# Four adjacency tiles skip the transposed DRAM copy and are re-read raw into a reserved SBUF slot, then transposed by the Vector engine in quarters

A Trainium2 kernel in raw Bass, reviewed for correctness before it was run.

## The reference

~~~python
import numpy as np
import jax
import jax.numpy as jnp
def _softmax(x, axis=-1):
    return jax.nn.softmax(x, axis=axis)
def _gelu(x):
    return jax.nn.gelu(x, approximate=True)
def _silu(x):
    return jax.nn.silu(x)
def _sigmoid(x):
    return jax.nn.sigmoid(x)
def _layernorm(x, axis=-1, eps=1e-05):
    m = jnp.mean(x, axis=axis, keepdims=True)
    v = jnp.var(x, axis=axis, keepdims=True)
    return (x - m) / jnp.sqrt(v + eps)
def _scatter_add(tgt, idx, src, axis=0):
    return tgt.at[idx].add(src)
def _segment_sum(src, seg, n):
    return jax.ops.segment_sum(src, seg, n)
kernel_name = 'mk_adj_preln_d4_adj_r2_98d958'
def setup_inputs(seed: int=0):
    np.random.seed(seed)
    _w = jnp.asarray
    def _rec_inputs():
        import jax
        import jax.numpy as jnp
        _gk = jax.random.key(seed)
        x = 0.0001732 + 1 * jax.random.normal(jax.random.fold_in(_gk, 1), (5120, 64), jnp.float32)
        _a = jax.random.bernoulli(jax.random.fold_in(_gk, 2), 0.0015625, (5120, 5120))
        _af = _a.astype(jnp.float32)
        _af = _af * jax.random.uniform(jax.random.fold_in(_gk, 3), (5120, 5120), jnp.float32, 0.05, 0.02)
        adj = _af
        return (x, adj)
    x, adj = _rec_inputs()
    def _L0_gnn_setup():
        import jax, jax.numpy as jnp
        import numpy as np
        N_USERS = 2048
        N_ITEMS = 3072
        EMB = 64
        LN_EPS = 1e-05
        key = jax.random.key(seed)
        ks = jax.random.split(key, 10)
        N = N_USERS + N_ITEMS
        ego = jax.random.normal(ks[0], (N, EMB), jnp.float32)
        adj = (jax.random.uniform(ks[1], (N, N), jnp.float32) < 0.01).astype(jnp.float32) * 0.02
        xav = float(np.sqrt(6.0 / (EMB + EMB)))
        W_u = jax.random.uniform(ks[2], (EMB, EMB), jnp.float32, -xav, xav)
        W_i = jax.random.uniform(ks[3], (EMB, EMB), jnp.float32, -xav, xav)
        diag_u = jax.random.uniform(ks[4], (N_USERS,), jnp.float32, 0.99, 1.01)
        diag_i = jax.random.uniform(ks[5], (N_ITEMS,), jnp.float32, 0.99, 1.01)
        par_u = jax.random.uniform(ks[6], (2,), jnp.float32, 0.0, 0.99)
        par_i = jax.random.uniform(ks[7], (2,), jnp.float32, 0.0, 0.99)
        ln_gamma = jnp.ones((EMB,), jnp.float32)
        ln_beta = jnp.zeros((EMB,), jnp.float32)
        return {'ego_embeddings': ego, 'adj': adj, 'W_u': W_u, 'diag_u': diag_u, 'par_u': par_u, 'W_i': W_i, 'diag_i': diag_i, 'par_i': par_i, 'ln_gamma': ln_gamma, 'ln_beta': ln_beta}
    _L0_gnn_all = _L0_gnn_setup()
    _L0_gnn_in = {k: v for k, v in _L0_gnn_all.items() if k in ('W_u', 'diag_u', 'par_u', 'W_i', 'diag_i', 'par_i', 'ln_gamma', 'ln_beta')}
    del _L0_gnn_all
    def _L1_gnn_setup():
        import jax, jax.numpy as jnp
        import numpy as np
        N = 8192
        D = 64
        key = jax.random.key(seed)
        kx, ka = jax.random.split(key)
        x = jax.random.normal(kx, (N, D), dtype=jnp.float32)
        adj = jax.random.uniform(ka, (N, N), dtype=jnp.float32)
        return {'x': x, 'adj': adj}
    _L1_gnn_all = _L1_gnn_setup()
    _L1_gnn_in = {k: v for k, v in _L1_gnn_all.items() if k in ()}
    del _L1_gnn_all
    def _L2_gnn_setup():
        import jax, jax.numpy as jnp
        import numpy as np
        N, F_IN, F_OUT, K = (8192, 64, 64, 3)
        key = jax.random.key(seed)
        k1, k2, k3, k4 = jax.random.split(key, 4)
        x = jax.random.normal(k1, (N, F_IN), dtype=jnp.float32)
        L_tilde = jax.random.normal(k2, (N, N), dtype=jnp.float32) / np.float32(np.sqrt(N))
        stdv = 1.0 / np.sqrt(F_OUT)
        weights = jax.random.uniform(k3, (K + 1, F_IN, F_OUT), dtype=jnp.float32, minval=-stdv, maxval=stdv)
        bias = jax.random.uniform(k4, (F_OUT,), dtype=jnp.float32, minval=-stdv, maxval=stdv)
        return {'x': x, 'L_tilde': L_tilde, 'weights': weights, 'bias': bias}
    _L2_gnn_all = _L2_gnn_setup()
    _L2_gnn_in = {k: v for k, v in _L2_gnn_all.items() if k in ('weights', 'bias')}
    del _L2_gnn_all
    def _L3_gnn_setup():
        import jax, jax.numpy as jnp
        import numpy as np
        N = 5000
        DIN = 64
        DOUT = 64
        key = jax.random.key(seed)
        kx, ka, kw = jax.random.split(key, 3)
        x = jax.random.normal(kx, (N, DIN), dtype=jnp.float32)
        u = jax.random.uniform(ka, (N, N), dtype=jnp.float32)
        adj = (u < 0.01).astype(jnp.float32)
        adj = jnp.maximum(adj, adj.T) * (1.0 - jnp.eye(N, dtype=jnp.float32))
        W = jax.random.normal(kw, (DIN, DOUT), dtype=jnp.float32) * (1.0 / np.sqrt(DIN))
        b = jnp.zeros((DOUT,), dtype=jnp.float32)
        return {'x': x, 'adj_matrix': adj, 'W': W, 'b': b}
    _L3_gnn_all = _L3_gnn_setup()
    _L3_gnn_in = {k: v for k, v in _L3_gnn_all.items() if k in ('W', 'b')}
    del _L3_gnn_all
    return {'x': x, 'adj': adj, 'L0_gnn_W_u': _L0_gnn_in['W_u'], 'L0_gnn_diag_u': _L0_gnn_in['diag_u'], 'L0_gnn_par_u': _L0_gnn_in['par_u'], 'L0_gnn_W_i': _L0_gnn_in['W_i'], 'L0_gnn_diag_i': _L0_gnn_in['diag_i'], 'L0_gnn_par_i': _L0_gnn_in['par_i'], 'L0_gnn_ln_gamma': _L0_gnn_in['ln_gamma'], 'L0_gnn_ln_beta': _L0_gnn_in['ln_beta'], 'L2_gnn_weights': _L2_gnn_in['weights'], 'L2_gnn_bias': _L2_gnn_in['bias'], 'L3_gnn_W': _L3_gnn_in['W'], 'L3_gnn_b': _L3_gnn_in['b']}
def reference(x, adj, L0_gnn_W_u, L0_gnn_diag_u, L0_gnn_par_u, L0_gnn_W_i, L0_gnn_diag_i, L0_gnn_par_i, L0_gnn_ln_gamma, L0_gnn_ln_beta, L2_gnn_weights, L2_gnn_bias, L3_gnn_W, L3_gnn_b):
    import jax
    import jax.numpy as jnp
    def _L0_gnn_ref(ego_embeddings, adj, W_u, diag_u, par_u, W_i, diag_i, par_i, ln_gamma, ln_beta):
        import jax, jax.numpy as jnp
        import numpy as np
        N_USERS = 2048
        N_ITEMS = 3072
        EMB = 64
        LN_EPS = 1e-05
        nu = diag_u.shape[0]
        res = ego_embeddings
        ego_u = ego_embeddings[:nu]
        ego_i = ego_embeddings[nu:]
        u = par_u[0] * par_u[1] * (diag_u[:, None] * ego_u @ W_u) + ego_u
        i = par_i[0] * par_i[1] * (diag_i[:, None] * ego_i @ W_i) + ego_i
        e = jnp.concatenate([u, i], axis=0)
        h = adj @ (adj.T @ e)
        mu = jnp.mean(h, axis=-1, keepdims=True)
        var = jnp.var(h, axis=-1, keepdims=True)
        out = (h - mu) * jax.lax.rsqrt(var + LN_EPS) * ln_gamma + ln_beta + res
        return out
    def _L1_gnn_ref(x, adj):
        import jax, jax.numpy as jnp
        import numpy as np
        N = 8192
        D = 64
        return jnp.matmul(adj, x)
    def _L2_gnn_ref(x, L_tilde, weights, bias):
        import jax, jax.numpy as jnp
        import numpy as np
        N, F_IN, F_OUT, K = (8192, 64, 64, 3)
        T_prev = x
        out = T_prev @ weights[0]
        T_curr = L_tilde @ x
        out = out + T_curr @ weights[1]
        for k in range(2, K + 1):
            T_next = 2.0 * (L_tilde @ T_curr) - T_prev
            out = out + T_next @ weights[k]
            T_prev, T_curr = (T_curr, T_next)
        return out + bias
    def _L3_gnn_ref(x, adj_matrix, W, b):
        import jax, jax.numpy as jnp
        import numpy as np
        N = 5000
        DIN = 64
        DOUT = 64
        n = adj_matrix.shape[0]
        a = adj_matrix + jnp.eye(n, dtype=adj_matrix.dtype)
        degree = jnp.sum(a, axis=1)
        d_is = jnp.power(degree, -0.5)
        d_is = jnp.where(jnp.isinf(d_is), 0.0, d_is)
        a_norm = d_is[:, None] * a * d_is[None, :]
        h = x @ W + b
        out = jnp.maximum(a_norm @ h, 0.0)
        return out
    h = jnp.maximum(_layernorm(x, axis=-1), 0.0)
    x = x + _L0_gnn_ref(h, adj, L0_gnn_W_u, L0_gnn_diag_u, L0_gnn_par_u, L0_gnn_W_i, L0_gnn_diag_i, L0_gnn_par_i, L0_gnn_ln_gamma, L0_gnn_ln_beta)
    h = jnp.maximum(_layernorm(x, axis=-1), 0.0)
    x = x + _L1_gnn_ref(h, adj)
    h = jnp.maximum(_layernorm(x, axis=-1), 0.0)
    x = x + _L2_gnn_ref(h, adj, L2_gnn_weights, L2_gnn_bias)
    h = jnp.maximum(_layernorm(x, axis=-1), 0.0)
    x = x + _L3_gnn_ref(h, adj, L3_gnn_W, L3_gnn_b)
    return x
_drawn_inputs = setup_inputs
def setup_inputs(seed=0):
    import zlib
    import numpy as np
    out = dict(_drawn_inputs(seed))
    spreads = {'L0_gnn_ln_gamma': (1.0, 0.2), 'L0_gnn_ln_beta': (0.0, 0.1), 'L3_gnn_b': (0.0, 0.292)}
    factors = {'L0_gnn_diag_u': 8.0, 'L0_gnn_diag_i': 8.0}
    for name, (base, spread) in spreads.items():
        noise = np.random.default_rng([zlib.crc32(name.encode()), seed]).standard_normal(out[name].shape)
        drawn = base * np.exp(spread * noise) if base else spread * noise
        out[name] = jnp.asarray(drawn.astype(out[name].dtype))
    for name, factor in factors.items():
        out[name] = (out[name] * factor).astype(out[name].dtype)
    return out
~~~

## The kernel before

This version passed the check below.

Parts that the change does not touch are left out, as marked.

~~~python
import concourse.bass as bass
from concourse import mybir
from contextlib import ExitStack
import numpy as np
F32 = mybir.dt.float32
ALU = mybir.AluOpType
ACT = mybir.ActivationFunctionType
AX = mybir.AxisListType
P = 128
N = 5120
D = 64
U = 2048
B = 512
SUB = B // P
NB = N // B
NT = N // P
ROWS = NB // 2
CH = 2 * SUB
PAIR = 2 * B
COLS = NT // 2
PER_ROW = CH // 2
CHUNKS = 6
GW = CHUNKS * P
NG = -(-N // GW)
CHUNKS_LAST = NT - (NG - 1) * CHUNKS
TURN_BANKS = 4
TURN_EARLY = {3: (0, 6), 5: (1, 6), 8: (2, 2)}
BEGUN = 2
SUMS_WITHIN = {5: 0, 7: 1, 10: 2}
SUMS_AHEAD = 4
X_PARTS = [(0, 2), (2, 5), (5, 10)]
PASSES = 5
MOVED_BANK = 3
VECTOR_FROM, VECTOR_LAST = 2, 0
VECTOR_CHUNKS = 1
EARLY_SLOTS = 1
LATE_SLOTS = 4
SLOTS = EARLY_SLOTS + NB + LATE_SLOTS
KEPT = CHUNKS_LAST // 2
ONCE = SLOTS + KEPT
AT_START = [0] + list(range(EARLY_SLOTS + NB, SLOTS)) + [ONCE] + list(range(EARLY_SLOTS + NB - KEPT, EARLY_SLOTS + NB))
OPEN_BANKS = 5
EPS = 1e-5
SQ = 32
STAGE_WORDS = CHUNKS * PAIR
TILE_WORDS = 2 * PAIR
class Chain:
    def __init__(self, eng, sem):
        self.eng, self.sem, self.n = eng, sem, 0
    def step(self, ins):
        ins.then_inc(self.sem, 1)
        self.n += 1
        self.eng.wait_ge(self.sem, self.n)
LAG = [7, 7, 7, 12]
NORM, MAKE = 3, 4
WEIGH = {0: 7, 3: 5}
READY = [11, 4, 4, 8, None]
WEIGHED = (0, 3)
KEPT_FROM = 12
EARLY_FROM, EARLY_EVERY, EARLY_ROWS = 2, 2, 2
def kept_slot(m, j):
    return SLOTS + j if m == 0 else EARLY_SLOTS + (m - 1) * KEPT + j
class Plan:
    def __init__(self):
        self.tiles = []
        self.step_tile = []
        self.rows = []
        self.row_no, self.end_step, self.ended = {}, {}, {}
        self.duals_in = {}
        self.first_own, self.last_own, self.first_dual, self.last_dual = {}, {}, {}, {}
        ready = {(0, b): 0 for b in range(ROWS)}
        covered = {(p, m): set() for p in range(PASSES) for m in range(ROWS)}
        for p in range(PASSES):
# ... lines 74 to 168 left out
            else:
                until = max(last_dual_step[p, m], self.end_step[p - 1, m]) + 2
            assert free[b][0] <= s, (group, s, free)
            free[b] = (until, group)
        self.loads, self.slot, self.load_no, self.slot_before = [], {}, {}, {}
        empty = [(i - len(AT_START), j, None) for i, j in enumerate(AT_START)]
        for n, (p, m, k, _) in enumerate(self.tiles):
            if p == 0 and k >= COLS - KEPT:
                self.slot[n] = kept_slot(m, k - (COLS - KEPT))
                if m >= 1:
                    empty.append((self.used_no(n), self.slot[n], n))
        loads_of = {}
        for n in range(len(self.tiles)):
            if n not in self.slot:
                place = min(empty, key=lambda x: x[0])
                empty.remove(place)
                _, j, self.slot_before[n] = place
                loads_of[j] = loads_of.get(j, 0) + 1
                self.slot[n], self.load_no[n] = j, loads_of[j]
                self.loads.append(n)
                if j != ONCE:
                    empty.append((self.used_no(n), j, n))
    def early_in_row(self, order, m, left, step, ready, covered):
        p, early, since, taken = PASSES - 1, {}, 0, set()
        if order.index(m) < EARLY_FROM:
            return early
        for after in range(left - 1, 0, -1):
            step, since = step + 1, since + 1
            some = [(row, k) for row in order[:EARLY_ROWS] for k in reversed(range(COLS))
                    if k // PER_ROW < row and k not in covered[p, row] and (row, k) not in taken
                    and ready.get((p, k // PER_ROW), 1 << 30) <= step]
            if some and since >= EARLY_EVERY and (m != order[-1] or after >= READY[p - 1]):
                early[after], step, since = some[0], step + 1, 0
                taken.add(some[0])
        return early
    def used_no(self, n):
        return self.dual_no[n] if n in self.dual_no else self.own_no[n]
    def row_at(self, step, delay, *passes):
        r = self.ended.get(step - delay)
        return [] if r is None or self.rows[r][0] not in passes else [r]
def gnn_stack(nc, x_d, adj_d, wu_d, du_d, pu_d, wi_d, di_d, pi_d, gam_d, bet_d, w2_d, b2_d, w3_d, b3_d, out_d):
    plan = Plan()
    ctx = ExitStack()
    with ctx:
        def sb(name, shape, dt=F32, stack=ctx):
            return stack.enter_context(nc.sbuf_tensor(name, shape, dt))
        def sem(name):
            return ctx.enter_context(nc.semaphore(name))
        adj_t = nc.dram_tensor("adj_t", (ROWS, P, NT * PAIR), F32, kind="Internal").ap()
        staged = sb("staged", [P, 2 * STAGE_WORDS])
        X = sb("X", [P, NT, D])
        E = sb("E", [P, NT, D])
# ... lines 221 to 250 left out
        S = [cen[1][:, i * SUB:(i + 1) * SUB, :] for i in range(2)]
        diag_rows = t_t[0:NT, 0:P]
        over_last = [sb(f"over_last{j}", [P, TILE_WORDS]) for j in range(NB)]
        over_wide = [sb(f"over_wide{j}", [P, TILE_WORDS]) for j in range(EARLY_SLOTS)]
        R = sb("R", [P, NT, D])
        C12 = sb("C12", [P, 2, NT, D])
        feat_t = sb("feat_t", [P, B])
        part = sb("part", [P, ROWS, B])
        over_staged = [staged[:, j * TILE_WORDS:(j + 1) * TILE_WORDS] for j in range(LATE_SLOTS)]
        y_sb = [staged[:, LATE_SLOTS * TILE_WORDS + i * B:LATE_SLOTS * TILE_WORDS + (i + 1) * B] for i in range(2)]
        c12_flat = C12[:, :, :, :].rearrange("p w t d -> p (w t d)")
        over_c12 = [c12_flat[:, j * TILE_WORDS:(j + 1) * TILE_WORDS] for j in range(KEPT)]
        over_y = staged[:, LATE_SLOTS * TILE_WORDS:(LATE_SLOTS + 1) * TILE_WORDS]
        whole = [w[:, :] for w in over_wide + over_last] + over_staged + over_c12 + [over_y]
        out_rows = sq
        C1, C2 = C12[:, 0], C12[:, 1]
        turned = [ctx.enter_context(nc.psum_tensor(f"turned{i}", [P, B], F32)) for i in range(TURN_BANKS)]
        acc = [ctx.enter_context(nc.psum_tensor(f"acc{i}", [P, B], F32)) for i in range(2)]
        t_acc = ctx.enter_context(nc.psum_tensor("t_acc", [P, B], F32))
        t_rows = ctx.enter_context(nc.psum_tensor("t_rows", [P, B], F32))
        aux = [t_acc, t_rows]
        aux_rows = [a[:, :].rearrange("p (a d) -> p a d", d=D) for a in aux]
        open_bank = [acc[1][:, :], acc[0][:, :]] + [turned[i][:, :] for i in range(OPEN_BANKS - 2)]
        weigh_bank = [turned[TURN_BANKS - 1], t_rows]
        feat_bank = t_rows
        weighed = turned[TURN_BANKS - 1][:, :].rearrange("p (a d) -> p a d", d=D)
        y_rows_bank = t_acc
        z_at = (LATE_SLOTS * TILE_WORDS + 2 * B, LATE_SLOTS * TILE_WORDS + 3 * B)
        z_sb = [staged[:, z:z + B] for z in z_at]
        raw_in = [sem(f"raw_in{s}") for s in range(NB)]
        whole_in = [sem(f"whole_in{s}") for s in range(len(whole))]
        stored = [sem(f"stored{s}") for s in range(2)]
        kept_stored = [sem(f"kept_stored{j}") for j in range(2)]
        early_in = sem("early_in")
        late_in = sem("late_in")
        weights_ready = sem("weights_ready")
        x_in = [sem(f"x_in{i}") for i in range(len(X_PARTS))]
        diag_in = sem("diag_in")
        diag_turned = sem("diag_turned")
        diag_ready = sem("diag_ready")
        made = sem("made")
        chunk_turned = sem("chunk_turned")
        chunk_copied = sem("chunk_copied")
        bank_moved = sem("bank_moved")
        vector_turned = sem("vector_turned")
        used = sem("used")
        deg_summed = sem("deg_summed")
        act_summed = sem("act_summed")
        h_added = sem("h_added")
# ... lines 300 to 323 left out
        feat_copied = sem("feat_copied")
        feat_mult = sem("feat_mult")
        mult_read = sem("mult_read")
        weigh_saved = sem("weigh_saved")
        x_ready = sem("x_ready")
        deg_ready = sem("deg_ready")
        dis_ready = sem("dis_ready")
        out_ready = sem("out_ready")
        out_stored = [sem(f"out_stored{i}") for i in range(2)]
        dve_step = sem("dve_step")
        pool_step = sem("pool_step")
        adj_v = adj_d.rearrange("(m a p) k -> p m a k", a=SUB, p=P)
        x_v = x_d.rearrange("(t p) d -> p t d", p=P)
        out_v = out_d.rearrange("(m a p) d -> p m a d", a=CH, p=P)
        FEATURES = [R, E, C2, C1, R]
        UNITS = 2 * ROWS
        END_V = 2 * ROWS + 4
        LN_START = [("start", m) for m in range(NB)]
        LN_H = []
        for m in range(ROWS + 1):
            LN_H += [("h", m)] * (m < ROWS) + [("x", m - 1)] * (m >= 1)
        LN_PASS = [(p, m) for p, m in plan.rows if p in WEIGHED]
        LN_NO = {x: i for i, x in enumerate(LN_START + LN_H + LN_PASS)}
        CENTRED_NO = {x: i for i, x in enumerate([x for x in LN_START + LN_H + LN_PASS if x[0] != "h"])}
        Y_READ_NO = {}
# ... lines 349 to 351 left out
        BY_TENSOR = [r for r, (p, m) in enumerate(plan.rows) if p == 3 or r + 1 == len(plan.rows)]
        BY_VECTOR = [r for r in range(len(plan.rows)) if r not in BY_TENSOR]
        def y_node(r):
            rows = y_rows_bank[:, :] if r in BY_TENSOR else z_sb[r % 2]
            return rows.rearrange("p (a d) -> p a d", d=D)
        def features_no(p, m):
            return m + 1 if p == 0 else ROWS + plan.row_no[p - 1, m] + 1
        def mult_no(r, batch=0):
            q = plan.weigh_no[r]
            return 2 * q + batch + 1 if q < ROWS else ROWS + q + 1
        def read_no(r, batch=0, half=0):
            q = plan.weigh_no[r]
            return 4 * q + 2 * batch + half + 1 if q < ROWS else 3 * ROWS + q + 1
        def wait_loaded(eng, n):
            if n in plan.load_no:
                eng.wait_ge(whole_in[plan.slot[n]], 16 * plan.load_no[n])
        def chunks(g):
            return CHUNKS_LAST if g == NG - 1 else CHUNKS
        def chunk_no(g, u, i):
            return g * (UNITS * CHUNKS) + u * chunks(g) + i
        def unit_no(g, u):
            return g * UNITS + u
        def raw_of(g, m):
            return raw_last[:, m] if g == NG - 1 else raw[:, m]
        def pair_no(g, m):
            return g * ROWS + m
        def staged_pair(g, m):
            i = pair_no(g, m) % 2
            return staged[:, i * STAGE_WORDS:(i + 1) * STAGE_WORDS]
        def turned_into(g, u):
# ... lines 382 to 384 left out
            return staged_pair(g, u // 2)[:, u % 2 * half:(u % 2 + 1) * half]
        def stored_by(g, u):
            if g == NG - 1:
                return kept_stored[u % 2], 16 * (u // 2 + 1)
# ... lines 389 to 396 left out
        PAIRS = [(g, m) for g in range(NG) for m in range(ROWS)]
        TURNS = [(g, m, j) for g, m in PAIRS for j in banks(g, m)]
        TURN_NO = {x: n for n, x in enumerate(TURNS)}
        MOVED_NO = {x: n + 1 for n, x in enumerate(x for x in TURNS if is_moved(*x))}
        COPIED_NO = {x: n + 1 for n, x in enumerate(x for x in TURNS if not is_moved(*x))}
        VECTOR_NO = {x: n + 1 for n, x in enumerate(x for x in PAIRS if by_vector(*x))}
        def last_turn(g, m, u):
            return [j for j in banks(g, m) if u == 1 or j < chunks(g)][-1]
        def wait_turned(eng, g, m):
            eng.wait_ge(chunk_turned, TURN_NO[g, m, banks(g, m)[-1]] + 1)
            if by_vector(g, m):
                eng.wait_ge(vector_turned, VECTOR_NO[g, m])
        def wait_copied(eng, g, m, u=1):
            eng.wait_ge(chunk_copied, COPIED_NO[g, m, last_turn(g, m, u)])
            if (g, m, MOVED_BANK) in MOVED_NO:
                eng.wait_ge(bank_moved, MOVED_NO[g, m, MOVED_BANK])
            if u == 1 and by_vector(g, m):
                eng.wait_ge(vector_turned, VECTOR_NO[g, m])
        def wait_stage_free(eng, g, m):
            p = pair_no(g, m) - 2
            if g < NG - 1 and p >= 0:
                eng.wait_ge(stored[p % 2], 16 * (p // 2 + 1))
                eng.wait_ge(used, 2 * p + 2)
        def sums_of(g, i):
            ahead = [(0, SUMS_AHEAD + 2 * i + j) for j in range(2)] if g == 0 else []
            behind = [(g + 1, 2 * i - 2 + j) for j in range(2)] if i >= 1 else [(g, NB - 2 + j) for j in range(2)]
            return [x for x in ahead if x[1] < NB] + [x for x in behind if 0 < x[0] < NG]
        PAIR_SUMS = [x for g in range(NG) for i in range(ROWS) for x in sums_of(g, i)]
        ACT_SUMS = [x for x in PAIR_SUMS if 0 < x[0] < NG - 1 or x[0] == NG - 1 and x[1] % 2 == 1 and x[1] < NB - 2]
        SUMS = [(0, m) for m in range(SUMS_AHEAD)] + [x for x in PAIR_SUMS if x not in ACT_SUMS]
        SUM_NO = {x: i + 1 for i, x in enumerate(SUMS)}
        ACT_SUM_NO = {x: SUB * (i + 1) for i, x in enumerate(ACT_SUMS)}
        def wait_summed(eng, g, m):
            if (g, m) in SUM_NO:
                eng.wait_ge(deg_summed, SUM_NO[g, m])
            else:
                eng.wait_ge(act_summed, ACT_SUM_NO[g, m])
        def of(m):
            return slice(m * SUB, (m + 1) * SUB)
        def of_pair(m):
            return slice(m * CH, (m + 1) * CH)
        def over_features(v, n=CH):
            return v.unsqueeze(2).broadcast_to([P, n, D])
        def over_nodes(v, n=CH):
            return v[:, :].unsqueeze(1).broadcast_to([P, n, D])
        def every_other(v, batch, odd):
# ... lines 443 to 447 left out
        N_STEPS = plan.steps
        TOTAL_UNITS = NG * UNITS
        block = ctx.enter_context(nc.Block())
        @block.sync
        def _(sp):
            def load_x(i):
                t = slice(X_PARTS[i][0] * SUB, X_PARTS[i][1] * SUB)
                sp.dma_start(X[:, t, :], x_v[:, t, :]).then_inc(x_in[i], 16)
            def load_first(m):
                sp.dma_start(raw[:, m], adj_v[:, m, :, 0:GW]).then_inc(raw_in[m], 16)
            load_x(0)
            sp.dma_start(diag_rows[0:U // P, :], du_d.rearrange("(t p) -> t p", p=P)).then_inc(diag_in, 16)
            sp.dma_start(diag_rows[U // P:NT, :], di_d.rearrange("(t p) -> t p", p=P)).then_inc(diag_in, 16)
            load_x(1)
            load_first(0)
            load_x(2)
            for m in range(1, NB):
                load_first(m)
            def store(g, m):
                wait_copied(sp, g, m)
                at = g * CHUNKS * PAIR
                sp.dma_start(adj_t[m, :, at:at + STAGE_WORDS], staged_pair(g, m)).then_inc(stored_by(g, 2 * m)[0], 16)
            def store_kept(u):
                wait_copied(sp, NG - 1, u // 2, u % 2)
                at = (NG - 1) * CHUNKS * PAIR + u % 2 * TILE_WORDS
                sp.dma_start(adj_t[u // 2, :, at:at + TILE_WORDS], turned_into(NG - 1, u)).then_inc(stored_by(NG - 1, u)[0], 16)
            def load_next(g, m):
                wait_turned(sp, g, m // 2)
                wait_summed(sp, g, m)
                src = adj_v[:, m, :, (g + 1) * GW:(g + 1) * GW + chunks(g + 1) * P]
                sp.dma_start(raw_of(g + 1, m), src).then_inc(raw_in[m], 16)
            def load_turned(n):
                p, m, k, dual = plan.tiles[n]
                j = plan.slot[n]
                sp.dma_start(whole[j], adj_t[m, :, k * TILE_WORDS:(k + 1) * TILE_WORDS]).then_inc(whole_in[j], 16)
            def first_load(n):
                p, m, k, dual = plan.tiles[n]
                g = (2 * k + 1) // CHUNKS
                for u in (2 * m, 2 * m + 1):
                    sp.wait_ge(*stored_by(g, u))
                load_turned(n)
            store(0, 0)
            load_next(0, 0)
            load_next(0, 1)
            for g in range(NG - 1):
                for i in range(ROWS):
                    after = (g, i + 1) if i + 1 < ROWS else (g + 1, 0)
                    if after[0] < NG - 1:
                        load_next(after[0], 2 * after[1])
                        store(*after)
                        load_next(after[0], 2 * after[1] + 1)
            first = iter(plan.loads[:len(AT_START)])
            first_load(next(first))
            sp.wait_ge(*stored_by(NG - 2, UNITS - 3))
            sp.wait_ge(used, unit_no(NG - 2, UNITS - 2))
            for _ in range(STAGE_WORDS // TILE_WORDS):
                first_load(next(first))
            store_kept(0)
            store_kept(1)
            sp.wait_ge(*stored_by(NG - 2, UNITS - 1))
            sp.wait_ge(used, unit_no(NG - 1, 0))
            for _ in range(LATE_SLOTS + 1 - STAGE_WORDS // TILE_WORDS):
                first_load(next(first))
            for u in range(2, UNITS):
                if u == UNITS - 1:
                    wait_turned(sp, NG - 1, u // 2)
                    wait_summed(sp, NG - 1, u)
                    for n in first:
                        first_load(n)
                store_kept(u)
            for u in range(UNITS - 2, UNITS):
                sp.wait_ge(*stored_by(NG - 1, u))
            sp.wait_ge(used, TOTAL_UNITS)
            for n in plan.loads[len(AT_START):]:
                sp.wait_ge(multiplied, plan.used_no(plan.slot_before[n]))
                load_turned(n)
        @block.tensor
        def _(pe):
            def multiply(v, t, tile, count, bank, start, stop):
                for c in range(count):
                    for h in range(2):
                        last = nc.tensor.matmul(bank[h * D:(h + 1) * D, :], v[:, t + c, :],
                                                tile[:, (2 * c + h) * B:(2 * c + h + 1) * B],
                                                start=start and c == 0, stop=stop and c == count - 1)
                return last
            def products_for_t(g, m):
                pe.wait_ge(raw_in[m], g * 16 + 16)
# ... lines 535 to 540 left out
                if m == NB - 1:
                    last.then_inc(t_done, 1)
            def wait_bank(x):
                if x in MOVED_NO:
                    pe.wait_ge(bank_moved, MOVED_NO[x])
                else:
                    pe.wait_ge(chunk_copied, COPIED_NO[x])
            def turn_banks(g, m, some):
                for j in some:
# ... lines 550 to 553 left out
                    for a in range(SUB):
                        b, sub = divmod(2 * a + h, SUB)
                        last = nc.tensor.transpose(turned[n % TURN_BANKS][:, a * P:(a + 1) * P],
                                                   raw_of(g, 2 * m + b)[:, sub, c * P:(c + 1) * P], ident[:, :])
                    last.then_inc(chunk_turned, 1)
            def turn_unit(g, u, some):
                turn_banks(g, u // 2, [u % 2 * chunks(g) + i for i in some if u % 2 * chunks(g) + i in banks(g, u // 2)])
# ... lines 561 to 563 left out
            for m in range(NB + 2):
                if m < NB:
# ... lines 566 to 570 left out
                    for i in range(2):
                        last = nc.tensor.transpose(ego_turning[m % 2][:, i * P:(i + 1) * P],
                                                   S[m % 2][:, 2 * i:2 * i + 2, :].rearrange("p a d -> p (a d)"), ident[:, :])
                    last.then_inc(ego_turned, 1)
                if 1 <= m <= NB:
                    r = m - 1
# ... lines 577 to 581 left out
                    for i in range(2):
                        last = nc.tensor.matmul(ego_product[:, 2 * i:2 * i + 2, :], ego_t[r % 2][:, i * P:(i + 1) * P],
                                                w_in[:, 0 if r * B < U else 1, :], start=True, stop=True)
                    last.then_inc(ego_mult, 1)
                if m >= 2:
                    pe.wait_ge(e_ready, m - 1)
# ... lines 588 to 590 left out
            def turn_t(g):
                pe.wait_ge(t_copied, g + 1)
                for b in range(chunks(g) // 2):
                    last = nc.tensor.transpose(t_rows[:, b * P:(b + 1) * P], t_t[:, b * P:(b + 1) * P], ident[:, :])
                last.then_inc(t_turned, 1)
            def rows_of_h(m):
                pe.wait_ge(h_added, (NG - 1) * ROWS + m + 1)
                if m >= 2:
                    pe.wait_ge(squared, LN_NO["h", m - 2] + 1)
                for a in range(SUB):
                    last = nc.tensor.matmul(aux[m % 2][:, a * P:(a + 1) * P], h_acc[:, m, a * P:(a + 1) * P],
                                            centring[:, :], start=True, stop=True)
                last.then_inc(h_rows, 1)
            def product_for_h(g, u):
                pair = pair_no(g, u // 2)
# ... lines 606 to 649 left out
            for s in range(N_STEPS):
# ... lines 651 to 655 left out
                if n is not None:
# ... lines 657 to 662 left out
                    multiply(FEATURES[p], 2 * k, whole[plan.slot[n]], 2, open_bank[plan.bank["own", p, m]], first, last_one) \
                        .then_inc(multiplied, 1)
                for r in [r for r in plan.row_at(s, 1, *range(PASSES)) if r in BY_TENSOR]:
                    pe.wait_ge(y_saved, r + 1)
                    if r > BY_TENSOR[0]:
                        pe.wait_ge(y_read, Y_READ_NO[BY_TENSOR[BY_TENSOR.index(r) - 1]])
                    for a in range(SUB):
                        last = nc.tensor.transpose(y_rows_bank[:, a * P:(a + 1) * P], y_sb[r % 2][:, a * P:(a + 1) * P],
                                                   ident[:, :])
                    last.then_inc(y_rows, 1)
                for r in [r for p in WEIGHED for r in plan.row_at(s, WEIGH[p], p)]:
                    q = plan.weigh_no[r]
                    pe.wait_ge(source_ready, q + 1)
                    if q >= 1:
                        pe.wait_ge(mult_read, read_no(r) - 1)
                        pe.wait_ge(weigh_saved, 4 * min(q, ROWS))
                    for i in range(SUB):
                        last = nc.tensor.transpose(feat_bank[:, i * P:(i + 1) * P],
                                                   cen[r % 2][:, 2 * i:2 * i + 2, :].rearrange("p a d -> p (a d)"), ident[:, :])
                    last.then_inc(feat_turned, 1)
                for batch in range(2):
                    for r in plan.row_at(s, WEIGH[0] + 1 + batch, 0):
# ... lines 685 to 691 left out
                        for i in range(2):
                            for odd in range(2):
                                rows = slice(odd * D, (odd + 1) * D)
                                nodes = slice((2 * batch + i) * P, (2 * batch + i + 1) * P)
                                last = nc.tensor.matmul(weigh_bank[odd][:, i * 4 * D:(i + 1) * 4 * D], feat_t[rows, nodes],
                                                        w0123[rows, :, :].rearrange("p w d -> p (w d)"), start=True, stop=True)
                        last.then_inc(feat_mult, 1)
                for r in plan.row_at(s, WEIGH[3] + 1, 3):
                    pe.wait_ge(feat_copied, plan.weigh_no[r] + 1)
                    for i in range(SUB):
                        last = nc.tensor.matmul(weighed[:, 2 * i:2 * i + 2, :], feat_t[:, i * P:(i + 1) * P], w3[:, :],
                                                start=True, stop=True)
                    last.then_inc(feat_mult, 1)
                for n in plan.duals_in.get(s, []):
                    p, m, k, _ = plan.tiles[n]
# ... lines 707 to 716 left out
        def _(act):
# ... lines 718 to 817 left out
            def last_group():
                g = NG - 1
                for i in range(ROWS):
                    if i == 0:
                        copy_t(g)
                    for u in (2 * i + 2, 2 * i + 3):
                        if u < UNITS:
                            copy_unit(g, u, range(CHUNKS_LAST))
                        if u == 2:
                            take_t(g)
                            act.wait_ge(*stored_by(NG - 2, UNITS - 1))
                    end_of_layer(2 * i)
                    end_of_layer(2 * i + 1)
# ... lines 831 to 834 left out
            for s in range(N_STEPS):
                if UNITS + s <= END_V:
                    end_of_layer(UNITS + s)
                for p, m in plan.parts_in.get(s, []):
                    act.wait_ge(multiplied, plan.dual_no[plan.last_dual[p, m]])
                    act.wait_ge(y_saved, plan.row_no[p - 1, m] + 1)
                    nc.scalar.activation(part[:, m, :], open_bank[plan.bank["dual", p, m]], ACT.Copy).then_inc(part_saved, 1)
                for r in plan.row_at(s, NORM, *WEIGHED):
                    square(plan.rows[r], cen[r % 2][:, :, :], sq[r % 2][:, :, :])
# ... lines 844 to 865 left out
            for i in range(2):
                act.wait_ge(out_stored[i], 16 * len(range(i, ROWS, 2)))
        @block.vector
        def _(dve):
# ... lines 870 to 875 left out
            def variance(row, squares, t):
                dve.wait_ge(squared, LN_NO[row] + 1)
                chain.step(nc.vector.tensor_reduce(rstd[:, t], squares, AX.X, ALU.add))
                nc.vector.tensor_scalar(rstd[:, t], rstd[:, t], 1.0 / D, EPS, ALU.mult, ALU.add).then_inc(var_ready, 1)
            def relu_norm(row, c, t, out):
                dve.wait_ge(pow_ready, LN_NO[row] + 1)
                return stt(out, c, 0.0, over_features(rstd[:, t], t.stop - t.start), ALU.max, ALU.mult)
            def sum_rows(g, m):
                dve.wait_ge(raw_in[m], g * 16 + 16)
                nc.vector.tensor_reduce(deg_part[:, of(m), g], raw_of(g, m), AX.X, ALU.add).then_inc(deg_summed, 1)
            for i in range(NB + 4):
                for j, (first, _) in enumerate(X_PARTS):
# ... lines 888 to 940 left out
            def move_bank(g, m):
                x = (g, m, MOVED_BANK)
                if x in MOVED_NO:
# ... lines 944 to 946 left out
                    nc.vector.tensor_copy(turned_into(g, 2 * m + u)[:, i * B:(i + 1) * B],
                                          turned[TURN_NO[x] % TURN_BANKS][:, :]).then_inc(bank_moved, 1)
            def turn_chunk(g, m):
                if by_vector(g, m):
# ... lines 951 to 962 left out
                    for q in range(4):
                        for b in range(4):
                            last = nc.vector.transpose(dst[b * SQ:(b + 1) * SQ, :, :, q * SQ:(q + 1) * SQ],
                                                       src[q * SQ:(q + 1) * SQ, :, :, c * P + b * SQ:c * P + (b + 1) * SQ])
                    last.then_inc(vector_turned, 1)
            def group(g):
                for i in range(ROWS):
# ... lines 970 to 988 left out
            last_group()
            dve.wait_ge(deg_summed, len(SUMS))
            dve.wait_ge(act_summed, SUB * len(ACT_SUMS))
            nc.vector.tensor_reduce(dis[:, :], deg_part[:, :, :], AX.X, ALU.add).then_inc(deg_ready, 1)
            def turn_squares(r):
                src = y_sb[r % 2].rearrange("p (a b n) -> p a b n", b=4, n=SQ)
                dst = z_sb[r % 2].rearrange("p (a h e c) -> p a h e c", h=2, e=2, c=SQ)
                for h in range(2):
                    for e in range(2):
                        q = 2 * h + e
                        for b in range(4):
                            last = nc.vector.transpose(dst[b * SQ:(b + 1) * SQ, :, h, e, :],
                                                       src[q * SQ:(q + 1) * SQ, :, b, :])
                last.then_inc(y_squares, 1)
            for s in range(N_STEPS):
                if UNITS + s <= END_V:
                    end_of_layer(UNITS + s)
                for batch in (1, 0):
                    for r in plan.row_at(s, WEIGH[0] + 1 + batch, 0):
                        p, m = plan.rows[r]
                        dve.wait_ge(feat_mult, mult_no(r, batch))
                        e, x = E[:, of_pair(m), :], X[:, of_pair(m), :]
                        for half, odd in enumerate((0, 1)):
                            if half == 1:
                                dve.wait_ge(weigh_saved, read_no(r, batch, 0))
                            ins = nc.vector.tensor_copy(every_other(e, batch, odd), weigh_view(odd)[:, :, 3, :])
                            if (batch, half) == (1, 1):
                                ins.then_inc(rows_ready, 1)
                            v = every_other(x, batch, odd)
                            nc.vector.tensor_tensor(v, weigh_view(odd)[:, :, 0, :], v, ALU.add).then_inc(mult_read, 1)
                        dve.wait_ge(mult_read, read_no(r, batch, 1))
                for r in plan.row_at(s, WEIGH[3] + 1, 3):
                    p, m = plan.rows[r]
                    dve.wait_ge(feat_mult, mult_no(r))
                    f = R[:, of_pair(m), :]
                    nc.vector.tensor_tensor(f, weighed, over_nodes(b3), ALU.add).then_inc(mult_read, 1)
                    dve.wait_ge(mult_read, read_no(r))
                    dve.wait_ge(dis_ready, 1)
                    nc.vector.tensor_tensor(f, f, over_features(dis[:, of_pair(m)]), ALU.mult).then_inc(rows_ready, 1)
                for r in plan.row_at(s, MAKE, *WEIGHED):
                    p, m = plan.rows[r]
# ... lines 1030 to 1035 left out
                for r in plan.row_at(s, 2, *range(PASSES)):
                    p, m = plan.rows[r]
                    x = X[:, of_pair(m), :]
                    if r in BY_TENSOR:
                        dve.wait_ge(y_rows, BY_TENSOR.index(r) + 1)
                    else:
                        dve.wait_ge(y_squares, BY_VECTOR.index(r) + 1)
                    node = y_node(r)
                    if p in WEIGHED:
                        nc.vector.tensor_tensor(x, node, x, ALU.add).then_inc(y_read, 1)
                        dve.wait_ge(y_read, Y_READ_NO[r])
                        centre((p, m), x, of_pair(m), cen[r % 2][:, :, :])
# ... lines 1048 to 1056 left out
                    else:
                        o = cen[r % 2][:, :, :]
                        nc.vector.tensor_tensor(o, node, R[:, of_pair(m), :], ALU.add).then_inc(y_read, 1)
                        dve.wait_ge(y_read, Y_READ_NO[r])
                        chain.step(stt(o, o, 0.0, over_features(dis[:, of_pair(m)]), ALU.max, ALU.mult))
                        if m >= 2:
                            dve.wait_ge(out_stored[m % 2], 16 * (m // 2))
                        nc.vector.tensor_tensor(out_rows[m % 2][:, :, :], o, x, ALU.add).then_inc(out_ready, 1)
                for r in plan.row_at(s, 1, *range(PASSES)):
                    p, m = plan.rows[r]
                    dve.wait_ge(multiplied, plan.own_no[plan.last_own[p, m]])
                    if r - 2 in BY_TENSOR:
                        dve.wait_ge(y_rows, BY_TENSOR.index(r - 2) + 1)
                    bank = open_bank[plan.bank["own", p, m]]
                    if (p, m) in plan.part_no:
                        dve.wait_ge(part_saved, plan.part_no[p, m] + 1)
                        ins = nc.vector.tensor_tensor(y_sb[r % 2], bank, part[:, m, :], ALU.add)
                    else:
                        ins = nc.vector.tensor_copy(y_sb[r % 2], bank)
                    ins.then_inc(y_saved, 1)
                    if r in BY_VECTOR:
                        dve.wait_ge(y_saved, r + 1)
                        turn_squares(r)
        @block.gpsimd
        def _(pool):
            op = nc.gpsimd
            chain = Chain(pool, pool_step)
            chain.step(op.memset(ident[:, :], 0.0))
            op.affine_select(out=ident[:, :], in_=ident[:, :], compare_op=ALU.not_equal, fill=1.0, base=0,
                             pattern=[[-1, P]], channel_multiplier=1).then_inc(made, 1)
            chain.step(op.memset(w3[:, :], 0.0))
            op.memset(w_in[:, :, :], 0.0).then_inc(made, 1)
            chain.step(op.memset(minus_half[:, :], -0.5))
            chain.step(op.memset(centring[:, :], 0.0))
            chain.step(op.memset(centring[0:D, 0:D], -1.0 / D))
            chain.step(op.memset(centring[D:2 * D, D:2 * D], -1.0 / D))
            pool.wait_ge(made, 2)
            op.tensor_tensor(centring[:, :], centring[:, :], ident[:, :], ALU.add).then_inc(made, 1)
            def raise_variances(rows, t):
                for row in rows:
                    pool.wait_ge(var_ready, LN_NO[row] + 1)
# ... lines 1098 to 1123 left out
_INS = ['x', 'adj', 'L0_gnn_W_u', 'L0_gnn_diag_u', 'L0_gnn_par_u', 'L0_gnn_W_i', 'L0_gnn_diag_i', 'L0_gnn_par_i',
        'L0_gnn_ln_gamma', 'L0_gnn_ln_beta', 'L2_gnn_weights', 'L2_gnn_bias', 'L3_gnn_W', 'L3_gnn_b']
def kernel(**inputs):
# ... lines 1127 to 1132 left out
    for name in _INS:
        a = _np.ascontiguousarray(inputs[name])
        arrays[f"in_{name}_dram"] = a
        args.append(nc.dram_tensor(f"in_{name}_dram", a.shape, _mybir.dt.from_np(a.dtype), kind="ExternalInput").ap())
    out = nc.dram_tensor("out_dram", (N, D), _mybir.dt.float32, kind="ExternalOutput").ap()
# ... lines 1138 to 1141 left out
~~~

## The change

The kernel keeps a transposed adjacency copy in DRAM and streams tiles of it through SBUF slots for five passes. This version shortens four of the staging stores by leaving out the last tile of each. Whenever a pass needs one of those tiles, its raw 128x128 blocks are loaded from the input into slot 0, which is reserved as a room for most of the run. The Vector engine then transposes them into the tile's own slot, in four pieces placed by the plan into steps where that engine has little to do.

~~~diff
--- before.py
+++ after.py
@@ -57,8 +57,14 @@
 READY = [11, 4, 4, 8, None]
 WEIGHED = (0, 3)
 KEPT_FROM = 12
 EARLY_FROM, EARLY_EVERY, EARLY_ROWS = 2, 2, 2
+UNSTORED = [(4, 5), (3, 8), (2, 11), (3, 14)]
+ROOM_BLOCKS = 2 * CH
+QUARTERS = 4
+BUSY_BEHIND = [(1, 2, 3, 4, 7, 8, 9), (1, 2, 3), (1, 2, 3), (1, 2, 3, 4, 6), (1, 2)]
+ROOM_LANDS, ROOM_AHEAD = 6, 8
+ROOM_FROM = 28
 def kept_slot(m, j):
     return SLOTS + j if m == 0 else EARLY_SLOTS + (m - 1) * KEPT + j
 class Plan:
     def __init__(self):
@@ -177,18 +183,53 @@
                 self.slot[n] = kept_slot(m, k - (COLS - KEPT))
                 if m >= 1:
                     empty.append((self.used_no(n), self.slot[n], n))
         loads_of = {}
+        self.turned_no = {}
+        last_raw = max(n for n in range(len(self.tiles)) if n not in self.slot and self.tiles[n][1:3] in UNSTORED)
         for n in range(len(self.tiles)):
             if n not in self.slot:
-                place = min(empty, key=lambda x: x[0])
+                no_room = n > last_raw or n in self.step_tile and self.step_tile.index(n) < ROOM_FROM
+                place = min((x for x in empty if no_room or x[1] != 0), key=lambda x: x[0])
                 empty.remove(place)
                 _, j, self.slot_before[n] = place
-                loads_of[j] = loads_of.get(j, 0) + 1
-                self.slot[n], self.load_no[n] = j, loads_of[j]
-                self.loads.append(n)
+                self.slot[n] = j
+                if self.tiles[n][1:3] in UNSTORED:
+                    self.turned_no[n] = len(self.turned_no) + 1
+                else:
+                    loads_of[j] = loads_of.get(j, 0) + 1
+                    self.load_no[n] = loads_of[j]
+                    self.loads.append(n)
+                if j == 0 and n < last_raw:
+                    self.room_after = n
                 if j != ONCE:
                     empty.append((self.used_no(n), j, n))
+                if n == last_raw:
+                    empty = [x for x in empty if x[1] != 0] + [(self.used_no(n), 0, n)]
+        self.place_turning()
+    def place_turning(self):
+        step_of = {}
+        for s, n in enumerate(self.step_tile):
+            for x in [n] * (n is not None) + self.duals_in.get(s, []):
+                step_of.setdefault(x, []).append(s)
+        products = [(n is not None) + len(self.duals_in.get(s, [])) for s, n in enumerate(self.step_tile)]
+        row_ends = {s + i for s, r in self.ended.items() for i in BUSY_BEHIND[self.rows[r][0]]}
+        self.rooms_before, self.quarters_in, end = {}, {}, 0
+        for n in self.turned_no:
+            free = step_of[self.slot_before[n]][-1]
+            asked = max(end + 1, free - ROOM_AHEAD, step_of[self.room_after][-1] + 1)
+            after = next(x for x in self.loads if self.slot_before[x] is not None and step_of[self.slot_before[x]][-1] >= asked)
+            self.rooms_before.setdefault(after, []).append(n)
+            s = max(free + 1, end + 1)
+            while sum(products[asked:s]) < ROOM_LANDS:
+                s += 1
+            for q in range(QUARTERS):
+                while s in row_ends:
+                    s += 1
+                self.quarters_in.setdefault(s, []).append((n, q))
+                end = s
+                s += 1
+            assert end < step_of[n][0], (self.tiles[n], end, step_of[n])
     def early_in_row(self, order, m, left, step, ready, covered):
         p, early, since, taken = PASSES - 1, {}, 0, set()
         if order.index(m) < EARLY_FROM:
             return early
@@ -261,8 +302,9 @@
         c12_flat = C12[:, :, :, :].rearrange("p w t d -> p (w t d)")
         over_c12 = [c12_flat[:, j * TILE_WORDS:(j + 1) * TILE_WORDS] for j in range(KEPT)]
         over_y = staged[:, LATE_SLOTS * TILE_WORDS:(LATE_SLOTS + 1) * TILE_WORDS]
         whole = [w[:, :] for w in over_wide + over_last] + over_staged + over_c12 + [over_y]
+        room_raw = over_wide[0][:, :].rearrange("p (b k) -> p b k", k=P)
         out_rows = sq
         C1, C2 = C12[:, 0], C12[:, 1]
         turned = [ctx.enter_context(nc.psum_tensor(f"turned{i}", [P, B], F32)) for i in range(TURN_BANKS)]
         acc = [ctx.enter_context(nc.psum_tensor(f"acc{i}", [P, B], F32)) for i in range(2)]
@@ -283,8 +325,10 @@
         kept_stored = [sem(f"kept_stored{j}") for j in range(2)]
         early_in = sem("early_in")
         late_in = sem("late_in")
         weights_ready = sem("weights_ready")
+        room_in = sem("room_in")
+        room_turned = sem("room_turned")
         x_in = [sem(f"x_in{i}") for i in range(len(X_PARTS))]
         diag_in = sem("diag_in")
         diag_turned = sem("diag_turned")
         diag_ready = sem("diag_ready")
@@ -332,8 +376,9 @@
         out_stored = [sem(f"out_stored{i}") for i in range(2)]
         dve_step = sem("dve_step")
         pool_step = sem("pool_step")
         adj_v = adj_d.rearrange("(m a p) k -> p m a k", a=SUB, p=P)
+        pair_v = adj_d.rearrange("(m a h p) k -> p m h a k", a=SUB, h=2, p=P)
         x_v = x_d.rearrange("(t p) d -> p t d", p=P)
         out_v = out_d.rearrange("(m a p) d -> p m a d", a=CH, p=P)
         FEATURES = [R, E, C2, C1, R]
         UNITS = 2 * ROWS
@@ -362,9 +407,11 @@
         def read_no(r, batch=0, half=0):
             q = plan.weigh_no[r]
             return 4 * q + 2 * batch + half + 1 if q < ROWS else 3 * ROWS + q + 1
         def wait_loaded(eng, n):
-            if n in plan.load_no:
+            if n in plan.turned_no:
+                eng.wait_ge(room_turned, plan.turned_no[n])
+            elif n in plan.load_no:
                 eng.wait_ge(whole_in[plan.slot[n]], 16 * plan.load_no[n])
         def chunks(g):
             return CHUNKS_LAST if g == NG - 1 else CHUNKS
         def chunk_no(g, u, i):
@@ -463,11 +510,17 @@
             load_x(2)
             for m in range(1, NB):
                 load_first(m)
             def store(g, m):
-                wait_copied(sp, g, m)
-                at = g * CHUNKS * PAIR
-                sp.dma_start(adj_t[m, :, at:at + STAGE_WORDS], staged_pair(g, m)).then_inc(stored_by(g, 2 * m)[0], 16)
+                at, words = g * CHUNKS * PAIR, STAGE_WORDS
+                if (m, (g + 1) * CHUNKS // 2 - 1) in UNSTORED:
+                    words = STAGE_WORDS - TILE_WORDS
+                    sp.wait_ge(chunk_copied, COPIED_NO[g, m, words // B - 1])
+                    if (g, m, MOVED_BANK) in MOVED_NO:
+                        sp.wait_ge(bank_moved, MOVED_NO[g, m, MOVED_BANK])
+                else:
+                    wait_copied(sp, g, m)
+                sp.dma_start(adj_t[m, :, at:at + words], staged_pair(g, m)[:, 0:words]).then_inc(stored_by(g, 2 * m)[0], 16)
             def store_kept(u):
                 wait_copied(sp, NG - 1, u // 2, u % 2)
                 at = (NG - 1) * CHUNKS * PAIR + u % 2 * TILE_WORDS
                 sp.dma_start(adj_t[u // 2, :, at:at + TILE_WORDS], turned_into(NG - 1, u)).then_inc(stored_by(NG - 1, u)[0], 16)
@@ -495,8 +548,19 @@
                     if after[0] < NG - 1:
                         load_next(after[0], 2 * after[1])
                         store(*after)
                         load_next(after[0], 2 * after[1] + 1)
+            def load_room(n):
+                p, m, k, dual = plan.tiles[n]
+                if plan.turned_no[n] > 1:
+                    sp.wait_ge(room_turned, plan.turned_no[n] - 1)
+                else:
+                    sp.wait_ge(multiplied, plan.used_no(plan.room_after))
+                for c in range(2):
+                    for h in range(2):
+                        at = (2 * c + h) * SUB
+                        sp.dma_start(room_raw[:, at:at + SUB, :],
+                                     pair_v[:, m, h, :, (2 * k + c) * P:(2 * k + c + 1) * P]).then_inc(room_in, 16)
             first = iter(plan.loads[:len(AT_START)])
             first_load(next(first))
             sp.wait_ge(*stored_by(NG - 2, UNITS - 3))
             sp.wait_ge(used, unit_no(NG - 2, UNITS - 2))
@@ -518,8 +582,10 @@
             for u in range(UNITS - 2, UNITS):
                 sp.wait_ge(*stored_by(NG - 1, u))
             sp.wait_ge(used, TOTAL_UNITS)
             for n in plan.loads[len(AT_START):]:
+                for x in plan.rooms_before.get(n, []):
+                    load_room(x)
                 sp.wait_ge(multiplied, plan.used_no(plan.slot_before[n]))
                 load_turned(n)
         @block.tensor
         def _(pe):
@@ -999,8 +1065,18 @@
                         for b in range(4):
                             last = nc.vector.transpose(dst[b * SQ:(b + 1) * SQ, :, h, e, :],
                                                        src[q * SQ:(q + 1) * SQ, :, b, :])
                 last.then_inc(y_squares, 1)
+            def turn_room(n, q):
+                if q == 0:
+                    dve.wait_ge(room_in, 64 * plan.turned_no[n])
+                    dve.wait_ge(multiplied, plan.used_no(plan.slot_before[n]))
+                tile = whole[plan.slot[n]].rearrange("p (b n) -> p b n", n=P)
+                for b in range(4):
+                    last = nc.vector.transpose(tile[b * SQ:(b + 1) * SQ, :, q * SQ:(q + 1) * SQ],
+                                               room_raw[q * SQ:(q + 1) * SQ, :, b * SQ:(b + 1) * SQ])
+                if q == QUARTERS - 1:
+                    last.then_inc(room_turned, 1)
             for s in range(N_STEPS):
                 if UNITS + s <= END_V:
                     end_of_layer(UNITS + s)
                 for batch in (1, 0):
@@ -1076,8 +1152,10 @@
                     ins.then_inc(y_saved, 1)
                     if r in BY_VECTOR:
                         dve.wait_ge(y_saved, r + 1)
                         turn_squares(r)
+                for n, q in plan.quarters_in.get(s, []):
+                    turn_room(n, q)
         @block.gpsimd
         def _(pool):
             op = nc.gpsimd
             chain = Chain(pool, pool_step)
~~~

## The check

The check is the build for the chip, then a run in the instruction-level simulator with its race detector on. The run must end, and the outputs must be finite and agree with the reference within bounds. The ways it can end:

A. it passes
B. a data race: two accesses to the same memory (SBUF, PSUM or DRAM) that nothing orders, a PSUM bank conflict among them
C. a semaphore race: a wait that different increments can meet, or an increment or clear that is not ordered with a wait and can change what the wait sees
D. deadlock or hang: instructions wait on each other for ever, whether the build finds the cycle, the simulator stops, or the run times out
E. NaN or inf turns up in an output or on the way
F. wrong values: finite, but they differ from the reference by more than the check allows
G. a read of memory that was never written or still holds another tile's data, or an access out of bounds
H. the build refuses the kernel: no space, an operand or instruction that the hardware rules do not allow, or a check of the builder such as low-precision accumulation
I. the chip stops the program with an error

## The review, before the run

**Layout.** The Tensor path fills bank `2c+h`, columns `a*P..`, from `divmod(2*a + h, SUB)`, which is row `m*1024 + (2a+h)*128 + p`. `pair_v` with "(m a h p) k" gives `m*1024 + a*256 + h*128 + p`, the same row. Columns `(2*k + c) * P` match `v[:, t + c, :]` with `t = 2k`. `room_raw` is 16 blocks of 128, exactly `TILE_WORDS` = 2048. `turn_room` covers all 16 (q, b) squares and swaps both the square and its place. A [32, n, 32] operand to `nc.vector.transpose` is already used by `turn_squares`. Values are only moved, so numerics are unchanged.

**Short store.** `(g+1)*3 - 1` hits 5, 8, 11, 14 for g = 1..4, so the skipped tile is always banks 8..11. `words` = 4096 and the wait is on bank 7. ACT copies in `TURNS` order, so that wait covers banks 0..7; a moved bank 3 would have its own `bank_moved` wait. The Vector-turned chunk appears to be banks 10 and 11, outside the store; the definition of `banks` is not shown. `stored` still gets 16 per pair. Reuse of banks 8..11 is ordered by `used >= 2p+2`, after products that waited for every bank. Raw reloads keep their own `wait_turned` and `wait_summed`.

**Unwritten DRAM.** Every unkept tile in `UNSTORED` enters `turned_no` and not `loads`, in every pass. Kept tiles have k >= 18, so none is in the list. No load reads the skipped words.

**Load counts.** `loads_of` rises only for real loads, so `whole_in` waits still match. The first eight loads must still take `AT_START`. A turned tile among them would have `slot_before` None and stop the build. Pass 0 appears to walk rows upward at 20 tiles a row, so the first such tile, in row 2, comes after step 40.

**Room (slot 0).**
- The first fill waits for `multiplied` of `room_after`. Kept slots start at 1, so nothing else owns slot 0.
- Later fills wait for `room_turned >= turned_no - 1`, raised by the last transpose of the previous tile.
- Four DMAs add 64, and the wait is `64 * turned_no`. No later fill can be in flight, so partial completions cannot meet it.
- After `last_raw`, slot 0 is handed on as `(used_no(n), 0, n)`. The next load waits for a product that itself waited for `room_turned`.
- A turned tile cannot land in slot 0, because `x[1] != 0` applies up to and including `last_raw`.

**Destination slot.** Quarter 0 waits for `multiplied` of `slot_before[n]`, and later quarters follow on the same engine. PE waits for `room_turned`, and the next load into the slot waits for that tile's product.

**Deadlock.** This deserves the least trust: `place_turning`, and `load_room` sitting in the in-order SP queue.
- SP reaches `after` having waited only for products at steps below `asked`.
- Quarters start at a step s > `asked`, because at least six products must lie between.
- `asked >= end + 1`, so the wait on the previous turn needs only DVE steps up to `end`.
- Those DVE steps need PE steps up to `end`, whose tiles precede `after` in load order.
- PE first needs the turned tile after `end`, which is asserted: `end < step_of[n][0]`.
- Two rooms before one load still obey `end + 1`.

All edges point to earlier steps, so there is no cycle, provided tiles are numbered in step order. That numbering is in a part not shown.

One slot fewer circulates, 14 instead of 15, for most of the steps. Tiles are freed after their own or dual product, so this should cost time only. A plan that does not fit would mostly trip an assert, an empty `min` or an exhausted `next` at build.

**Space.** No SBUF is added, and there are two more semaphores. 12 turned tiles take `room_in` to 768. `ROOM_BLOCKS` is unused.

A 83%, B 4%, C 1%, D 5%, E 0.5%, F 2.5%, G 1.5%, H 2%, I 0.5%

Forecast: A

## The result

The version passed the check. It also gave the right result on a Trainium2 chip.

## Which parts matter

Each of these was run through the same check:

- the change without its part at lines 366 to 469 (from `if n in plan.load_no:`) of the kernel before: failed with a data race ("RaceCondition: Single-core race (core 0) / READ(staged) without proper synchronization with prior op WRITE(staged) which is DVE instruction #641, but this READ is only synchronized with DVE instructions through #639. / Prior Instruction I-9563 : DVE StreamTranspose wait:S[multiplied]>=39 out=[dt.float32@staged_set:[[12288, 32], [128, 16], [1, 32]]] in=[dt.float32@over_wide0_set:[[2048, 32], [128, 16], [1, 32]]] ")
- the change without its part at lines 499 to 522 (from `first = iter(plan.loads[:len(AT_START)])`) of the kernel before: deadlocked ("DeadlockException: Deadlock detected! / simulate(): machine quiescent with 16 timeline(s) still parked — deadlock: /   core 0 I-10480: parked on SemWait { wait: SyncWait { sync_type: semaphore, id: 158, ant_name: Some("var_ready"), wait_mode: sem_ge_imm, wait_value: Some(22), wait_reg: None }, receive_overhead_ns: 35 }")
- the change without its part at lines 1003 to 1080 (from `for s in range(N_STEPS):`) of the kernel before: deadlocked ("DeadlockException: Deadlock detected! / simulate(): machine quiescent with 17 timeline(s) still parked — deadlock: /   core 0 I-10326: parked on SemWait { wait: SyncWait { sync_type: semaphore, id: 158, ant_name: Some("var_ready"), wait_mode: sem_ge_imm, wait_value: Some(23), wait_reg: None }, receive_overhead_ns: 35 }")

## Why

**The tile's own slot, Vector write against later read.** `wait_loaded` now sends a turned tile to `eng.wait_ge(room_turned, plan.turned_no[n])`. These tiles are not in `plan.load_no`, so the old test would give them no wait at all.

The first run shows this. The part left out held both this branch and the shortened `store`. With it gone, the race detector names a write to `staged` by a StreamTranspose reading `over_wide0_set`. It also names a read that is "only synchronized with DVE instructions through #639", against write #641. The restored `store` writes and waits as the passing version did, so the missing branch explains the race. The tool text does not name the reader's engine; in the code the reader is a matmul on that slot.

**The room, DMA write against Vector read.** Each fill is four DMAs of 16 on `room_in`, and quarter 0 waits for `64 * plan.turned_no[n]`. The next fill waits for `room_turned` at `turned_no - 1`. Two fills are therefore never in flight on one semaphore, and 64 per tile means all four landed. A wait on 16 per tile would let the Vector engine read blocks still arriving (not run).

**Reuse of the slots.** The first fill of slot 0 waits for `multiplied` of `plan.room_after`. Quarter 0 waits for `multiplied` of `slot_before[n]` before overwriting the tile's slot. The tool text shows such a wait on the write, `wait:S[multiplied]>=39`. Dropping either wait could open a write over a tile still being read (not run).

**The cycle SP, Vector, PE.** Two runs break the handshake, one at each end.

- Without `load_room`, nothing raises `room_in`. In the Vector code the first `turn_room` stands before the later variances, so the engine stops there. Pool, waiting in `raise_variances`, is parked on `var_ready` at 22.
- Without `turn_room`, nothing raises `room_turned`. PE would stop at the first product of a turned tile, the Vector engine would then lack a `feat_mult` count, and Pool is parked at 23.

`LN_START` and `LN_H` have ten entries each, so 22 and 23 are the second and third rows of `LN_PASS`. The later stop in the second case fits the plan: quarters are placed before the first use, as `assert end < step_of[n][0]` demands. The printed lines show only a wait on `var_ready`, which in the code shown is Pool's, a victim; the Vector and PE waits are read from the code.

In the full version `place_turning` keeps the order acyclic. `asked` is at least `end + 1`, so SP's wait for the previous turn looks back. At least `ROOM_LANDS` products lie between the request and the first quarter.

**The shortened store.** `words` is 6144 - 2048 = 4096, which is banks 0 to 7. It waits for bank 7 on `chunk_copied`, and for bank 3 on `bank_moved` when that bank was moved. The skipped words of `adj_t` stay unwritten, and no load reads them, because every tile of `UNSTORED` goes to `turned_no` and not to `self.loads`. One such tile left in `loads` would read unwritten DRAM, which the simulator fills with NaN (not run).

**Values.** Row `m*1024 + (2a+h)*128 + p` in `pair_v` equals the Tensor path's `divmod(2 * a + h, SUB)`. `turn_room` swaps each 32x32 square and its place.

**Not settled.** No run separates the store from `wait_loaded`, drops a slot-reuse wait, or shifts the planned steps. The full schedule is not printed, and nothing here measures speed.

## On a chip

The DMA skill page says a DMA's completion increments arrive per engine and an intermediate count does not tell which bytes landed, so on a chip the order of arrival of the four room loads can vary; the code waits for the full 64 per tile with no later fill in flight. The result states that the version was also right on a Trainium2 chip, but nothing shown covers other timings or speed.

## The review in hindsight

The forecast was right. The deciding step was the deadlock walk: "All edges point to earlier steps, so there is no cycle", built on `asked` being at least `end + 1` and on the assert in `place_turning`. The two deadlocked runs confirm that both ends of that handshake are load-bearing, and the racing run confirms the line "PE waits for `room_turned`".

One sentence is too strong: "A turned tile cannot land in slot 0, because `x[1] != 0` applies up to and including `last_raw`." The filter is lifted when `no_room` holds, which includes any tile whose step is below `ROOM_FROM`, 28. What closes the case is the review's own estimate, under another heading, that the first turned tile comes after step 40. That estimate was never tied to this claim, and it rests on the walk of pass 0, whose code is left out.

## What to carry to other kernels

When some tiles stop arriving by DMA and are produced by an engine instead, check every consumer's wait: a lookup keyed on loads silently gives such tiles no wait, and the run without the new branch raced for that reason. Trace the new producer and its consumer as a pair on each in-order queue, since leaving out either end stopped the whole machine. In such a deadlock the wait printed first can belong to a victim, here Pool on `var_ready`, so follow it back to the semaphore that nothing raises. When several DMAs share one semaphore, wait for the full sum and let no later DMA on it start before that, because the DMA skill page says a partial count does not tell which bytes have landed.
